# A change to a kernel

A Trainium2 kernel in raw Bass. Each change is traced through the code before it is run; then its result is given, and at the end why.

## The inputs

From the reference program:

~~~python
kernel_name = 'mk_conv_attn_hybrid_d4_conv_nchw128_r4_6cc230'
~~~

The reference program's inputs, by name, type and shape:

~~~text
x: float32 [32, 32, 16, 16]
L0_conv_g: float32 [32]
L0_conv_w_qkv: float32 [384, 32]
L0_conv_mem_kv: float32 [2, 4, 32, 4]
L0_conv_w_out: float32 [32, 128]
L0_conv_b_out: float32 [32]
L1_conv_weight_comp: float32 [32, 169]
L1_conv_kpe: float32 [1, 1, 51, 51]
L2_attn_v_matrix: float32 [4, 8, 1, 32, 32]
L2_attn_q_matrix: float32 [4, 8, 1, 32, 32]
L2_ffn_router_w: float32 [32, 8]
L2_ffn_router_b: float32 [8]
L2_ffn_expert_w: float32 [8, 32, 32]
L2_ffn_expert_b: float32 [8, 32]
L3_attn_Wq: float32 [32, 32]
L3_attn_bq: float32 [32]
L3_attn_Wk: float32 [32, 32]
L3_attn_bk: float32 [32]
L3_attn_Wv: float32 [32, 32]
L3_attn_bv: float32 [32]
L3_attn_Wu: float32 [32, 64]
L3_attn_bu: float32 [64]
L3_attn_pos_w: float32 [1023]
L3_attn_ln_gamma: float32 [64]
L3_attn_ln_beta: float32 [64]
L3_attn_Wf: float32 [64, 32]
L3_attn_bf: float32 [32]
L3_ffn_ffn_w1: float32 [33, 19, 32, 128]
L3_ffn_ffn_b1: float32 [33, 19, 128]
L3_ffn_ffn_w2: float32 [33, 19, 128, 32]
L3_ffn_ffn_b2: float32 [33, 19, 32]
L3_ffn_wq: float32 [33, 19, 32, 32]
L3_ffn_wk: float32 [33, 19, 32, 32]
L3_ffn_wv: float32 [33, 19, 32, 32]
L3_ffn_wo: float32 [33, 19, 32, 32]
L3_ffn_attn_mask: bool [33, 19]
L3_ffn_ffn_mask: bool [33, 19]
~~~

## The kernel

This version passes the check below. Parts that the changes do not touch are left out, as marked.

~~~python
import concourse.bass as bass
import numpy as np
from concourse import mybir
from contextlib import ExitStack
F32 = mybir.dt.float32
BF16 = mybir.dt.bfloat16
I32 = mybir.dt.int32
ALU = mybir.AluOpType
ACT = mybir.ActivationFunctionType
AXX = mybir.AxisListType.X
B, C, H, W = 32, 32, 16, 16
N = H * W
J, G = 4, 8
S = N // 128
COLS = G * N
CH = 512
NCH = COLS // CH
# ... lines 18 to 21 left out
KS, CONV_P = 51, 13
R = H - 1
# ... lines 24 to 27 left out
E = 8
AH, AHD = 4, 8
NB, NOPS, HID = 33, 19, 128
EARLY = 128 + 2 * 23 * W + 384 + C + MEM + 128 + B + 2 + CONV_P ** 2
LASTING = 3 * 128 + AH * 32 + 32 + E + J + E + 2 * C + 9 + 7 * 128 + J * E + NOPS + NB + 1 + AH
# ... lines 33 to 35 left out
def gather_squares(pe, m, bank, sq, g, first, final):
    for q in range(QN):
        mm = pe.matmul(m.ps[32 * q:32 * q + 32, bank, 0:NQ], m.gather[:, g, :],
                       sq[:, g * N + q * NQ:g * N + (q + 1) * NQ], start=first, stop=final)
# ... lines 40 to 43 left out
    for bank, g0, g1 in SPREAD_SETS:
# ... lines 45 to 51 left out
    bank, g0, g1 = SPREAD_SETS[k // BANKS_FREE]
    at = (2 * k - g0) * NQ
# ... lines 54 to 56 left out
def token_norm(m, sem, name, parts, outs, eps, mean_w, gamma=None, ready=None):
# ... lines 58 to 60 left out
    squared = sem(name + "_squared")
# ... lines 62 to 67 left out
    ps = m.ps
# ... lines 69 to 71 left out
    def run_pe(pe):
# ... lines 73 to 78 left out
        for k in range(NCH):
            pe.wait_ge(squared, n * (k + 1))
# ... lines 81 to 100 left out
    def run_act(act):
        for k in range(NCH):
            for i in range(n):
                act.wait_ge(centred, n * k + i + 1)
                act.activation(ch(sq[i], k), ch(outs[i], k), ACT.Square).then_inc(squared, 1)
# ... lines 106 to 157 left out
def linear_attention(nc, m, sem):
    ps = m.ps
    UN = G // 2 * J
    LAG = 8
    ek, ekt, vt, qt, qf = m.r0, m.r1, m.r2, m.r3, m.r0
    xn = m.tmpA
    squared = sem("la_squared")
# ... lines 165 to 200 left out
    order = [("k", u) for u in range(UN)] + [(p, u) for u in range(UN) for p in ("q", "v")]
    def bank_free(eng, w):
        if w >= 4:
            p, u = order[w - 4]
# ... lines 205 to 217 left out
    with nc.Block() as block:
        @block.tensor
        def _(pe):
            for k in range(NCH):
                pe.wait_ge(squared, k + 1)
# ... lines 223 to 229 left out
            def project(w):
                p, u = order[w]
                j, g = unit(u)
                rows = slice(32 * j, 32 * j + 32)
                bank_free(pe, w)
                if p == "k":
                    mm = pe.matmul(ps[:, w % 4, :], m.wqkv[rows, 128:256], xn[rows, g * N:(g + 2) * N],
# ... lines 237 to 262 left out
            for w in range(3 * UN + LAG):
# ... lines 264 to 273 left out
                if w >= UN + LAG and (w - UN - LAG) % 2 == 0:
                    transposes("q", (w - UN - LAG) // 2)
# ... lines 276 to 306 left out
        def _(dve):
# ... lines 308 to 332 left out
            dve.tensor_tensor(m.em[:, :].rearrange("p (b m) -> p b m", m=MEM),
                              m.memk[:, None, :].broadcast_to([128, B, MEM]),
                              m.knegmax[:, :, None].broadcast_to([128, B, MEM]), ALU.add).then_inc(memshift_done, 1)
# ... lines 336 to 342 left out
            for u in range(UN):
# ... lines 344 to 349 left out
                dve.tensor_tensor(q, p, by_head(m.qmax[:, st]).unsqueeze(3).broadcast_to([128, J, HEADS, DH]),
# ... lines 351 to 365 left out
            for q in range(B // 4):
                dve.wait_ge(ctx_ready, q + 1)
                dve.tensor_tensor(m.ct[:, 4 * q:4 * q + 4, :], ps[:, q % 4, :].rearrange("p (b d) -> p b d", b=4),
                                  m.blkone[:, None, :].broadcast_to([128, 4, 128]), ALU.mult).then_inc(ctx_copied, 1)
            dve.wait_ge(memsum, 4)
            dve.wait_ge(w2_ready, 1)
            dve.tensor_tensor(m.w2[:, :, :], ps[:, 4:6, :].rearrange("p a (b c) -> p (a b) c", c=C),
                              m.ksum[:, :, None].broadcast_to([128, B, C]), ALU.mult).then_inc(w2_scaled, 1)
# ... lines 374 to 379 left out
        def _(act):
            for k in range(NCH):
                c = slice(k * CH, (k + 1) * CH)
                act.activation(m.tmpB[:, c], m.z[:, c], ACT.Square).then_inc(squared, 1)
# ... lines 384 to 421 left out
        def _(sp):
# ... lines 423 to 426 left out
            for half, dst in enumerate((m.bl, m.br)):
# ... lines 428 to 432 left out
        def _(pool):
            pool.wait_ge(w_scaled, 1)
            for i, at in enumerate((2 * 128, 0)):
                pool.tensor_tensor(m.wvq[:, i, :].rearrange("p (j n) -> p j n", j=J),
                                   m.wqkv[:, at:at + 128].unsqueeze(1).broadcast_to([128, J, 128]),
                                   m.blkone[:, 0:128:C].unsqueeze(2).broadcast_to([128, J, 128]),
                                   ALU.mult).then_inc(wvq_made, 1)
            wc = m.wcomp[:, :].rearrange("c (a b) -> c a b", a=CONV_P)
            for q, (lo, hi) in enumerate(CLASS_SPANS):
                n = hi - lo + 1
                pool.tensor_copy(m.wclass[:, :, R - hi:R - lo + 1],
                                 wc[:, CLASS0:CLASS0 + CLASSES, CLASS0 + q:CLASS0 + q + 1]
                                 .broadcast_to([C, CLASSES, n])).then_inc(classes, 1)
            pool.tensor_tensor(m.memv_b[:, :, :], m.memv[:, None, :].broadcast_to([128, B, 128]),
                               m.memmask[:, :, None].broadcast_to([128, B, 128]), ALU.mult).then_inc(memv_masked, 1)
            for u in range(UN):
                q = tile(qt, u).rearrange("p j (h d) -> p j h d", h=HEADS)
                pool.wait_ge(qinv_ready, u + 1)
                pool.tensor_tensor(q, q, by_head(m.qinv[:, 16 * u:16 * u + 16]).unsqueeze(3)
                                   .broadcast_to([128, J, HEADS, DH]), ALU.mult).then_inc(qnorm_done, 1)
def peripheral_convolution(nc, m, sem, d):
    ps = m.ps
# ... lines 455 to 554 left out
def linear_transformer(nc, m, sem):
    ps = m.ps
# ... lines 557 to 588 left out
    def spread(dve, dst, src):
        return dve.tensor_tensor(dst.rearrange("p g (j c) -> p g j c", j=J),
                                 src.unsqueeze(2).broadcast_to([128, GH, J, 32]),
                                 m.blkone[:, :].rearrange("p (j c) -> p j c", j=J).unsqueeze(1)
                                 .broadcast_to([128, GH, J, 32]), ALU.mult)
    norm = token_norm(m, sem, "ln1", [m.x], [m.z], EPS_T, m.blkmean)
    with nc.Block() as block:
# ... lines 596 to 661 left out
        def _(dve):
            norm.dve(dve)
            for hf in HALVES:
                dve.wait_ge(g_ready[hf], 1)
                dve.tensor_tensor(half(gbd, hf), by_batch(ps[:, 5 + 2 * hf, :]),
                                  m.blkone[:, None, :].broadcast_to([128, GH, 128]), ALU.mult).then_inc(g_masked[hf], 1)
            for L in range(LAYERS):
                for hf in HALVES:
# ... lines 670 to 672 left out
                    dve.scalar_tensor_tensor(half(m.amat, hf), by_batch(bank_mw(hf)), 1.0 / (N * ZHEADS),
                                             m.ident32[:, None, :].broadcast_to([128, GH, 32]),
# ... lines 675 to 709 left out
def mixture_of_experts(nc, m, sem):
    ps = m.ps
# ... lines 712 to 730 left out
    with nc.Block() as block:
# ... lines 732 to 782 left out
        def _(dve):
# ... lines 784 to 793 left out
            dve.wait_ge(logits_ready, 1)
            step(dve.tensor_tensor(l, lots(ps[:, 0, :]), m.rb[:, None, :].broadcast_to(bc), ALU.add))
            step(dve.tensor_reduce(st[:, 0, :], l, AXX, ALU.max))
            rank = m.rank[:, None, :].broadcast_to(bc)
            step(dve.tensor_tensor(l, l, st[:, 0, :].unsqueeze(2).broadcast_to(bc), ALU.subtract))
            step(dve.scalar_tensor_tensor(k, l, 0.0, rank, ALU.is_ge, ALU.mult))
            step(dve.tensor_reduce(st[:, 1, :], k, AXX, ALU.max))
            step(dve.tensor_tensor(one, k, st[:, 1, :].unsqueeze(2).broadcast_to(bc), ALU.is_equal))
            step(dve.scalar_tensor_tensor(k, one, -3.0e38, l, ALU.mult, ALU.add))
            step(dve.tensor_reduce(st[:, 3, :], k, AXX, ALU.max))
            step(dve.tensor_tensor(k, k, st[:, 3, :].unsqueeze(2).broadcast_to(bc), ALU.is_ge))
            step(dve.tensor_tensor(k, k, rank, ALU.mult))
            step(dve.tensor_reduce(st[:, 1, :], k, AXX, ALU.max))
            step(dve.tensor_tensor(sel, k, st[:, 1, :].unsqueeze(2).broadcast_to(bc), ALU.is_equal))
            step(dve.tensor_tensor(sel, sel, one, ALU.add))
            dve.wait_ge(exp_done, 1)
            step(dve.tensor_tensor(sel, sel, lots(m.elg), ALU.mult))
            step(dve.tensor_reduce(st[:, 1, :], sel, AXX, ALU.add))
            step(dve.reciprocal(st[:, 2, :], st[:, 1, :]))
            step(dve.tensor_tensor(sel, sel, st[:, 2, :].unsqueeze(2).broadcast_to(bc), ALU.mult))
            g4 = m.sel2[:, :].rearrange("p (t e) -> p t e", t=G * S)
            r4 = m.key[:, :].rearrange("p (t e) -> p t e", t=G * S)
            dve.tensor_copy(m.gparts[:, :, 0, :], g4).then_inc(parts_made, 1)
            dve.wait_ge(parts_made, 2)
            step(dve.tensor_tensor(r4, g4, m.gparts[:, :, 0, :], ALU.subtract))
            dve.tensor_copy(m.gparts[:, :, 1, :], r4).then_inc(parts_made, 1)
            dve.wait_ge(parts_made, 3)
            step(dve.tensor_tensor(r4, r4, m.gparts[:, :, 1, :], ALU.subtract))
            dve.tensor_copy(m.gparts[:, :, 2, :], r4).then_inc(parts_made, 1)
            dve.wait_ge(repeated, 16 * J * 4)
            for w in range(NW):
                k, grp, j = steps_of[w]
                dve.wait_ge(gate_ready, w + 1)
                if w >= GZ and w % J == 0:
                    dve.wait_ge(out_ready, (w - GZ) // J + 1)
                dve.tensor_tensor(m.gz[:, w % GZ, :], m.zrep[:, j, k * CH:(k + 1) * CH], ps[:, w % GATE_BANKS, :],
                                  ALU.mult).then_inc(gated, 1)
                if w % E == E - 1 and k >= 1:
                    add(dve, k - 1)
            add(dve, NCH - 1)
        @block.scalar
        def _(act):
            norm.act(act)
            act.wait_ge(steps, 3)
            act.activation(m.elg[:, :], m.lg[:, :], ACT.Exp).then_inc(exp_done, 1)
            gt_ps = ps[:, 1:3, :].rearrange("p a n -> p (a n)").bitcast(BF16)
            for h in range(2):
                act.wait_ge(gt_ready, h + 1)
                act.activation(m.gt[:, h * 1024:(h + 1) * 1024], gt_ps[:, h * 1024:(h + 1) * 1024],
                               ACT.Copy).then_inc(gt_copied, 1)
        @block.gpsimd
        def _(pool):
            pool.memset(m.gparts[:, :, 3, :], 0.0).then_inc(parts_made, 1)
def squared_attention(nc, m, sem):
    ps = m.ps
    z = m.z
    vm = m.vm
    vtok = m.tmpA
    exact = [m.tmpB, m.rstd]
    q, k_ = exact
    projected = sem("sa_projected")
    silu_done = sem("sa_silu_done")
    q_masked = sem("sa_q_masked")
    v_ready = sem("sa_v_ready")
    v_biased = sem("sa_v_biased")
    v_done = sem("sa_v_done")
    v_masked = sem("sa_v_masked")
    scores_ready = sem("sa_scores_ready")
    causal_done = sem("sa_causal_done")
    below_squared = sem("sa_below_squared")
    diag_squared = [sem("sa_diag_squared_v"), sem("sa_diag_squared_p")]
    act_done = sem("sa_act_done")
    pv_ready = sem("sa_pv_ready")
    pv_copied = sem("sa_pv_copied")
    order = [(g, h, jp) for g in range(G) for h in range(AH) for jp in range(2)]
    NU = len(order)
    UG = NU // G
    SLOTS = 8
    LAG = 6
    def rows_of(j):
        return slice(32 * j, 32 * j + 32)
    def diagonal(u):
        return m.att[:, u % SLOTS, :, :].rearrange("p k (d n) -> p k d n", n=128)[:, :, 0::2, :]
    norm = token_norm(m, sem, "ln3", [m.x], [m.z], EPS_T, m.blkmean)
    with nc.Block() as block:
        @block.tensor
        def _(pe):
            norm.pe(pe)
            for x in range(2):
                for k in range(NCH):
                    if x == 0:
                        pe.wait_ge(norm.done, max(k + 1, BANKS_FREE))
                    pe.matmul(ps[:, NCH * x + k, :], m.wqkbd[:, x, :], z[:, k * CH:(k + 1) * CH],
                              start=True, stop=True).then_inc(projected, 1)
            for t in range(G * S):
                if t % 4 == 0:
                    pe.wait_ge(silu_done, NCH + t // 4 + 1)
                mm = pe.matmul(ps[:, NCH + t // 4, (t % 4) * 128:(t % 4) * 128 + 128], z[:, t * 128:(t + 1) * 128],
# ... lines 892 to 913 stand in the diff
                    pe.matmul(ps[:, 6 + g % 2, N:2 * N], vtok[:, (2 * g + s) * 128:(2 * g + s + 1) * 128],
                              m.relt[:, s, :], start=(s == 0), stop=(s == S - 1))
            def values(u0):
                g, h, _ = order[u0]
                if u0 % UG == 0:
                    if g == 0:
                        pe.wait_ge(v_biased, NCH)
                    if g >= 2:
                        pe.wait_ge(pv_copied, g - 1)
                    position(g)
                    pe.wait_ge(v_masked, g + 1)
                pe.wait_ge(act_done, u0 + 2)
                for s in range(S):
                    at = 0 if s == 0 else N
                    for k in range(2):
                        for u in (u0, u0 + 1):
                            j = 2 * order[u][2] + k
                            mm = pe.matmul(ps[rows_of(j), 6 + g % 2, s * 128:N], vm[:, (2 * g + s) * J + j, h, :],
                                           m.att[:, u % SLOTS, k, at:at + N - s * 128],
                                           start=(h == 0 and s == 0), stop=(h == AH - 1 and s == S - 1))
                            if k == 1 and s == S - 1:
                                mm.then_inc(pv_ready, 1)
# ... lines 936 to 942 stand in the diff
        def _(dve):
            norm.dve(dve)
            def mask_queries(k, h):
                if h == 0:
                    dve.wait_ge(silu_done, k + 1)
                c = slice(k * CH, (k + 1) * CH)
                dve.tensor_scalar(m.qm[:, h, c], q[:, c], m.hcol[:, h:h + 1], None, ALU.mult).then_inc(q_masked, 1)
            def copy_out(g):
                dve.wait_ge(pv_ready, UG * (g + 1))
                dve.tensor_copy(m.sapa[:, :, g * N:(g + 1) * N],
                                ps[:, 6 + g % 2, :].rearrange("p (i n) -> p i n", i=2)).then_inc(pv_copied, 1)
            for k in range(2):
                for h in range(AH):
                    mask_queries(k, h)
            for k in range(NCH):
                dve.wait_ge(v_ready, k + 1)
                dve.tensor_tensor(vtok[:, k * CH:(k + 1) * CH].rearrange("p (a d) -> p a d", d=32),
                                  ps[:, NCH + k, :].rearrange("p (a d) -> p a d", d=32),
                                  m.bv[:, None, :].broadcast_to([128, 16, 32]), ALU.add).then_inc(v_biased, 1)
            for u in range(NU):
                dve.wait_ge(scores_ready, u + 1)
                if u >= SLOTS:
                    dve.wait_ge(pv_ready, u - SLOTS + 1)
                dve.tensor_tensor(diagonal(u),
                                  ps[:, 2 * (u % 3):2 * (u % 3) + 2, :]
                                  .rearrange("p k (d n) -> p k d n", n=128)[:, :, 0:3:2, :],
                                  m.causal[:, None, None, :].broadcast_to([128, 2, 2, 128]),
                                  ALU.mult).then_inc(causal_done, 1)
                if u % 2:
                    dve.wait_ge(causal_done, u)
                    dve.tensor_tensor(diagonal(u - 1), diagonal(u - 1), diagonal(u - 1),
                                      ALU.mult).then_inc(diag_squared[0], 1)
                if 2 <= u < 2 + 2 * AH:
                    mask_queries(2 + (u - 2) // AH, (u - 2) % AH)
                if u % UG == UG - 1 and u > UG:
                    copy_out(u // UG - 1)
            copy_out(G - 1)
        @block.scalar
        def _(act):
            norm.act(act)
            for x in range(2):
                for k in range(NCH):
                    c = slice(k * CH, (k + 1) * CH)
                    act.wait_ge(projected, NCH * x + k + 1)
                    act.activation(exact[x][:, c], ps[:, NCH * x + k, :], ACT.Silu,
                                   bias=m.bqk[:, x:x + 1]).then_inc(silu_done, 1)
            def silu_values(k):
                c = slice(k * CH, (k + 1) * CH)
                act.wait_ge(v_biased, k + 1)
                act.activation(vtok[:, c], vtok[:, c], ACT.Silu).then_inc(v_done, 1)
            def silu(u):
                a = m.att[:, u % SLOTS, :, :].rearrange("p k n -> p (k n)")
                act.wait_ge(diag_squared[u % 2], u // 2 + 1)
                act.wait_ge(below_squared, u + 1)
                act.activation(a, a, ACT.Silu, scale=1.0 / AHD).then_inc(act_done, 1)
            silu_values(0)
            for u in range(NU):
                act.wait_ge(causal_done, u + 1)
                act.activation(m.att[:, u % SLOTS, :, 128:N], ps[:, 2 * (u % 3):2 * (u % 3) + 2, 128:N],
                               ACT.Square).then_inc(below_squared, 1)
                if u >= 2:
                    silu(u - 2)
                if 2 <= u <= NCH:
                    silu_values(u - 1)
            silu(NU - 2)
            silu(NU - 1)
        @block.gpsimd
        def _(pool):
            def mask_values(g):
                if g % 2 == 0:
                    pool.wait_ge(v_done, g // 2 + 1)
                t = slice(S * J * g, S * J * (g + 1))
                pool.tensor_tensor(vm[:, t, :, :], vtok[:, 2 * g * 128:2 * (g + 1) * 128]
                                   .rearrange("p (t d) -> p t d", d=32).unsqueeze(2).broadcast_to([128, S * J, AH, 32]),
                                   m.headmask[:, None, :, :].broadcast_to([128, S * J, AH, 32]),
                                   ALU.mult).then_inc(v_masked, 1)
            mask_values(0)
            for u in range(1, NU, 2):
                pool.wait_ge(causal_done, u + 1)
                pool.tensor_tensor(diagonal(u), diagonal(u), diagonal(u), ALU.mult).then_inc(diag_squared[1], 1)
                if u % UG == 3 and u // UG < G - 1:
                    mask_values(u // UG + 1)
    gamma = [(m.gam[:, i:i + 1], m.bet[:, i:i + 1]) for i in range(2)]
    norm = token_norm(m, sem, "sa_norm", [m.sa, m.pa], [m.sa, m.pa], EPS_A, m.blkmean64, gamma)
    u_ready = sem("sa_u_ready")
    gated = sem("sa_gated")
    f_ready = sem("sa_f_ready")
    relu_done = sem("sa_relu_done")
    summed = sem("sa_summed")
    both = ((1, m.pa), (0, m.sa))
    last_norm = token_norm(m, sem, "ln4", [m.x], [m.h], EPS_T, m.blkmean,
                           ready=lambda eng, k: eng.wait_ge(summed, NCH + k + 1))
    with nc.Block() as block:
        @block.tensor
        def _(pe):
            norm.pe(pe)
            for w, (i, _) in enumerate(both):
                pe.wait_ge(norm.done, 2 * BANKS_FREE if w == 0 else 2 * NCH)
                for k in range(NCH):
                    pe.matmul(ps[:, 4 * w + k, :], m.wubd[:, i, :], z[:, k * CH:(k + 1) * CH],
                              start=True, stop=True).then_inc(u_ready, 1)
            for k in range(NCH):
                pe.wait_ge(gated, NCH + k + 1)
                for i, part in enumerate((m.sa, m.pa)):
                    mm = pe.matmul(ps[:, k, :], m.wfbd[:, i, :], part[:, k * CH:(k + 1) * CH],
                                   start=(i == 0), stop=(i == 1))
                mm.then_inc(f_ready, 1)
            last_norm.pe(pe)
        @block.vector
        def _(dve):
            norm.dve(dve)
            for w, (i, part) in enumerate(both):
                for k in range(NCH):
                    c = slice(k * CH, (k + 1) * CH)
                    dve.wait_ge(norm.shifted, 2 * k + i + 1)
                    dve.wait_ge(u_ready, NCH * w + k + 1)
                    dve.scalar_tensor_tensor(part[:, c], ps[:, 4 * w + k, :], m.bu[:, i:i + 1], part[:, c],
                                             ALU.add, ALU.mult).then_inc(gated, 1)
            for k in range(NCH):
                c = slice(k * CH, (k + 1) * CH)
                dve.tensor_tensor(m.x[:, c], m.x[:, c], z[:, c], ALU.add).then_inc(summed, 1)
            for k in range(NCH):
                c = slice(k * CH, (k + 1) * CH)
                dve.wait_ge(relu_done, k + 1)
                dve.wait_ge(summed, k + 1)
                dve.tensor_tensor(m.x[:, c], m.x[:, c], m.tmpB[:, c], ALU.add).then_inc(summed, 1)
            last_norm.dve(dve)
        @block.scalar
        def _(act):
            norm.act(act)
            for k in range(NCH):
                act.wait_ge(f_ready, k + 1)
                act.activation(m.tmpB[:, k * CH:(k + 1) * CH], ps[:, k, :], ACT.Relu,
                               bias=m.bf[:, 0:1]).then_inc(relu_done, 1)
            last_norm.act(act)
def routed_blocks(nc, m, sem):
    ps = m.ps
    h = m.h
    TOP = 64
    ut, htok, y0 = m.tmpA, m.tmpB, m.y0
    NU = 2 * G
    go = {e: sem("rb_go_" + e) for e in ("sp", "pe", "act")}
    go_dve = sem("rb_go_dve")
    settled = sem("rb_settled")
    matrices = sem("rb_matrices")
    dve_through = sem("rb_dve_through")
    cleared = sem("rb_cleared")
    probed = sem("rb_probed")
    loaded = sem("rb_loaded")
    NLOAD = 3
    up_loaded = sem("rb_up_loaded")
    mats_ready = sem("rb_mats_ready")
    mats_masked = sem("rb_mats_masked")
    u_ready = sem("rb_u_ready")
    u_copied = sem("rb_u_copied")
    ht_ready = sem("rb_ht_ready")
# ... lines 1099 to 1106 left out
    pv_ready = sem("rb_pv_ready")
# ... lines 1108 to 1118 left out
    per_block = [loaded, up_loaded, matrices, mats_ready, mats_masked, u_ready, u_copied, ht_ready, ht_copied, s_ready, max_done, negated,
                 exp_done, t_ready, t_copied_a, t_copied_v, pv_ready, inv_done, y0_done, y_ready, y_copied,
# ... lines 1121 to 1127 left out
    with nc.Block() as block:
        @block.sync
        def _(sp):
            regs = registers(sp, "sp")
            state(sp, go["sp"], regs)
            with sp.While(lambda: sp.snap(regs[0]) < NB):
# ... lines 1134 to 1137 left out
                sp.dma_start(m.w1[:, :], row(m.d_w1).broadcast_to([J, C, HID])).then_inc(up_loaded, 16)
                sp.dma_start(m.wsm[:, :, :].rearrange("d k (j c) -> d k j c", j=J),
                             row(m.d_small)[0].rearrange("d (k c) -> d k c", k=4)[:, :, None, :]
                             .broadcast_to([C, 4, J, C])).then_inc(matrices, 16)
                sp.dma_start(m.w2f[:, :], row(m.d_w2)[0]).then_inc(loaded, 16)
                sp.dma_start(m.b1[:, :], row(m.d_b1)[0]).then_inc(loaded, 16)
                sp.dma_start(m.b2[:, :], row(m.d_b2).broadcast_to([J, C, 1])).then_inc(loaded, 16)
                state(sp, go["sp"], regs)
        @block.tensor
        def _(pe):
# ... lines 1148 to 1152 left out
            def attention():
# ... lines 1154 to 1159 left out
                for i, (a, b) in enumerate(((0, 1), (2, 3))):
# ... lines 1161 to 1167 left out
                def scores(u):
                    g, jp = divmod(u, 2)
                    if u == 0:
                        pe.wait_ge(ht_copied, NCH)
                    if u % 4 == 0:
                        pe.wait_ge(u_copied, u // 4 + 1)
                    if u >= 2:
                        pe.wait_ge(exp_done, 4 * (u - 1))
                    for s in range(S):
                        for i in range(2):
                            rows = slice(32 * (2 * jp + i), 32 * (2 * jp + i) + 32)
                            mm = pe.matmul(ps[:, 2 * (u % 2) + i, s * N:(s + 1) * N],
                                           ut[rows, g * N + s * 128:g * N + (s + 1) * 128],
                                           h[rows, g * N:(g + 1) * N], start=True, stop=True)
                    mm.then_inc(s_ready, 1)
# ... lines 1183 to 1196 left out
                def values(u):
                    g, jp = divmod(u, 2)
                    if jp == 0 and g >= 2:
                        pe.wait_ge(y0_done, g - 1)
                    pe.wait_ge(t_copied_a, u + 1)
                    pe.wait_ge(t_copied_v, u + 1)
                    for part in range(2):
                        for s in range(S):
                            t = 2 * g + s
                            for i in range(2):
                                j = 2 * jp + i
                                rows = slice(32 * j, 32 * j + 32)
                                lhsT = htok[:, t * 128 + 32 * j:t * 128 + 32 * j + 32] if part == 0 else m.ones32[:, :]
                                mm = pe.matmul(ps[rows, 6 + g % 2, part * N:(part + 1) * N], lhsT,
                                               m.ext[:, u % 2, (2 * i + s) * N:(2 * i + s + 1) * N],
                                               start=(s == 0), stop=(s == S - 1))
                    mm.then_inc(pv_ready, 1)
                scores(0)
                scores(1)
                for u in range(NU):
                    transposes(u)
                    if u + 2 < NU:
                        scores(u + 2)
                    if u >= 1:
                        values(u - 1)
                values(NU - 1)
# ... lines 1223 to 1227 left out
            def feed_forward():
                pe.wait_ge(up_loaded, 16)
                def up(w):
                    k, j = divmod(w, J)
                    rows = slice(32 * j, 32 * j + 32)
                    if w >= 6:
                        pe.wait_ge(relu_a if w % 2 == 0 else relu_v, (w - 6) // 2 + 1)
                    pe.matmul(ps[:, w % 6, :], m.w1[rows, :], h[rows, k * CH:(k + 1) * CH],
# ... lines 1236 to 1266 left out
        def _(act):
# ... lines 1268 to 1279 left out
            def attention():
# ... lines 1281 to 1283 left out
                def copy_transposed(u):
                    act.wait_ge(t_ready, u + 1)
                    if u >= 2:
                        act.wait_ge(pv_ready, u - 1)
# ... lines 1288 to 1290 left out
                for u in range(NU):
# ... lines 1292 to 1302 left out
                copy_transposed(NU - 1)
# ... lines 1304 to 1338 left out
        def _(dve):
            regs = registers(dve, "dve")
            def choose():
# ... lines 1342 to 1356 left out
                step(dve.tensor_tensor(m.cprod[:, :, :], m.codes[:, :, :],
                                       one[:, None, :].broadcast_to([1, NB + 1, NOPS]), ALU.mult))
# ... lines 1359 to 1373 left out
                for x in list(go.values()) + [go_dve]:
                    dve.sem_inc(x, 1)
            def attention():
# ... lines 1377 to 1383 left out
                def copy_transposed(u):
                    dve.wait_ge(t_ready, u + 1)
                    if u >= 2:
                        dve.wait_ge(pv_ready, u - 1)
                    dve.tensor_copy(m.ext[:, u % 2, 2 * N:4 * N], ps[:, 5, :]).then_inc(t_copied_v, 1)
                def normalise(g):
                    dve.wait_ge(pv_ready, 2 * (g + 1))
# ... lines 1391 to 1394 left out
                for u in range(NU):
# ... lines 1396 to 1429 left out
                    dve.nop()
                choose()
                state(dve, go_dve, regs)
    with nc.Block() as block:
        @block.vector
        def _(dve):
            for k in range(NCH):
                c = slice(k * CH, (k + 1) * CH)
                dve.tensor_tensor(m.x[:, c], m.x[:, c], h[:, c], ALU.add).then_inc(added, 1)
        @block.sync
        def _(sp):
            stored = sem("rb_stored")
            for k in range(NCH):
                sp.wait_ge(added, k + 1)
                sp.dma_start(m.d_out.rearrange("(g j) c n -> (j c) g n", j=J)[:, 2 * k:2 * k + 2, :],
                             m.x[:, k * CH:(k + 1) * CH].rearrange("p (g n) -> p g n", g=2)).then_inc(stored, 16)
            sp.wait_ge(stored, 16 * NCH)
def place(nc, m, ctx):
    def sb(name, shape, dt=F32):
        return ctx.enter_context(nc.sbuf_tensor(name, shape, dt))
    m.ps = ctx.enter_context(nc.psum_tensor("ps", [128, 8, CH], F32))
    R_ = sb("R", [128, 4 * B * N])
    P_ = sb("P", [128, 2 * COLS])
    Q_ = sb("Q", [128, 2 * COLS])
    m.x = sb("x", [128, COLS])
    m.z = sb("z", [128, COLS])
    m.tmpA = sb("tmpA", [128, COLS])
    m.tmpB, m.rstd = Q_[:, 0:COLS], Q_[:, COLS:2 * COLS]
    def view(at, names, dims, dt=F32, base=R_):
        size = 1
        for d in dims:
            size *= d
        t = base[:, at:at + (size // 2 if dt == BF16 else size)]
        if dt != F32:
            t = t.bitcast(dt)
        if len(dims) == 1:
            return t
        letters = "abcde"[:len(dims)]
        kw = {letters[i]: dims[i] for i in range(1, len(dims))}
        return t.rearrange(f"p ({' '.join(letters)}) -> p {' '.join(letters)}", **kw)
    r = B * N
    m.r0, m.r1, m.r2, m.r3 = (view(i * r, "", [B, N]) for i in range(4))
    m.memv_b = view(0, "", [B, 128], base=P_)
    m.wvq = view(COLS + 1024, "", [2, 512], base=Q_)
    m.ct = view(0, "", [B, 128], base=Q_)
    m.big = view(0, "", [S, H, CH])
    m.co = view(3 * r + 4608, "", [C // 4, N])
    at = 2 * r
    m.qv = view(at, "", [LAYERS * ZHEADS * (128 + 32)])
    m.qbd = view(at, "", [LAYERS, ZHEADS, 128]); at += LAYERS * ZHEADS * 128
    m.vt4 = view(at, "", [LAYERS * ZHEADS * 32]); at += LAYERS * ZHEADS * 32
    m.gbd = view(at, "", [G, 128]); at += G * 128
    m.abd = view(at, "", [G, 128]); at += G * 128
    m.pmat = view(at, "", [G, ZHEADS * 32]); at += G * ZHEADS * 32
    m.amat = view(at, "", [G, 32]); at += G * 32
    m.wt = view(at, "", [G, 32]); at += G * 32
    m.rmat = view(at, "", [G, 32]); at += G * 32
    at = 3 * r + COLS + 1024
    m.ew4 = view(at, "", [E // 4, C])
    m.zrep = view(r, "", [J, COLS])
    m.sele = view(3 * r + 4608 + COLS, "", [E, 128], BF16)
    at = 0
    nl = G * S * J * E
    m.lg = view(at, "", [nl]); at += nl
    m.elg = view(at, "", [nl]); at += nl
    m.key = view(at, "", [nl]); at += nl
    m.one1 = view(at, "", [nl]); at += nl
    m.sel2 = view(at, "", [nl]); at += nl
    m.gparts = view(at, "", [G * S, 4, 32], BF16); at += G * S * 64
    m.stat = view(at, "", [4, G * S * J]); at += 4 * G * S * J
    m.gt = view(at, "", [COLS], BF16); at += COLS // 2
    m.gz = view(2 * r, "", [8, CH])
    m.vm = view(2 * r, "", [G * S * J, AH, 32])
    m.qm = view(0, "", [AH, COLS])
    m.att = view(3 * r, "", [8, 2, 3 * 128])
    m.y0 = view(3 * r + 8 * 768, "", [COLS])
    m.sapa = view(r, "", [2, COLS])
    m.sa, m.pa = m.sapa[:, 0, :], m.sapa[:, 1, :]
    m.h = view(0, "", [COLS])
    m.ex = view(2 * r, "", [2, 4 * N])
    m.ext = view(2 * r + 8 * N, "", [2, 4 * N])
    m.z1 = view(2 * r - 8 * CH, "", [8, CH])
    def packed(t, dims_of):
        out, at = [], 0
        for dims in dims_of:
            out.append(view(at, "", dims, base=t))
            at += int(np.prod(dims))
        assert at == t.shape[1]
        return out
    m.early = sb("early", [128, EARLY])
    (m.exchange, m.ol, m.orr, m.wqkv, m.wo, m.memk, m.memv, m.memmask, m.gcol, m.bout, wcomp) = packed(
        m.early, [[128], [23 * W], [23 * W], [384], [C], [MEM], [128], [B], [1], [1], [CONV_P * CONV_P]])
    m.wcomp = wcomp[0:C]
    m.lasting = sb("lasting", [128, LASTING])
    (m.ident, m.blkone, m.causal, m.headmask, m.ident32, m.rank, m.jmask, m.rb, m.ebrep, m.bv, m.gam,
     m.bet, m.bu, m.bf, m.bqk, m.wqkbd, m.wvbd, m.rwbd, m.wubd, m.wfbd, revop, revstep, m.hcol) = packed(
        m.lasting, [[128], [128], [128], [AH, 32], [32], [E], [J], [E], [C], [C], [2], [2], [2], [1], [2],
                    [2, 128], [128], [J * E], [2, 128], [2, 128], [NOPS], [NB + 1], [AH]])
    m.revop, m.revstep = revop[0:1], revstep[0:1]
    m.gather = sb("gather", [128, G, B])
    m.scatter = sb("scatter", [128, G, 128])
    m.identb = sb("identb", [128, 128], BF16)
    m.blkmean = sb("blkmean", [128, 128])
    m.blkmean64 = sb("blkmean64", [128, 128])
    m.sele32 = view(3 * r + 7168, "", [E, 128])
    m.ones32 = sb("ones32", [128, 32])
    m.eps = sb("eps", [128, 2])
    m.gs = sb("gs", [128, 1])
    m.small = sb("small", [128, 4])
    m.bst = sb("bst", [128, 6 * G])
    m.bag = sb("bag", [128, 2 * G])
    m.std8 = sb("std8", [128, G])
    m.inv8 = sb("inv8", [128, G])
    m.kmax = sb("kmax", [128, B])
    m.knegmax = sb("knegmax", [128, B])
    m.ksum = sb("ksum", [128, B])
    m.memsum = sb("memsum", [128, B])
    m.em = m.blkmean
    m.emt = m.blkmean64
    m.qmax, m.qsum, m.qinv = (m.z[:, i * 256:(i + 1) * 256] for i in range(3))
    m.w2 = view(0, "", [B, C], base=P_)
    m.wclass = view(COLS + 512, "", [CLASSES, 2 * R + 1], base=Q_)[0:C]
    m.bl = view(3 * r, "", [C, W])
    m.br = view(3 * r + CH, "", [C, W])
    m.bparts = (view(0, "", [3, CH], BF16, base=P_), view(3 * r + 3200, "", [3, CH], BF16))
    m.onehot = (view(3 * r + 3200 + 768, "", [23 * W], BF16), view(3 * r + 3200 + 768 + 192, "", [23 * W], BF16))
    m.kmat = view(2 * CH, "", [S, N], base=P_)
    m.ebpart = sb("ebpart", [128, 3, C], BF16)
    m.ebbd = sb("ebbd", [128, 3, 128], BF16)
    m.relt = sb("relt", [128, S, N])
    m.kmat_rev = m.relt
    m.wsm = view(COLS + 12 * N + 6 * CH + 2 * N + 1280, "", [4, 128])[0:C]
    m.w1 = view(0, "", [HID], base=m.early)
    m.w2f = view(128, "", [C], base=m.early)
    m.b1 = sb("b1", [128, 1])
    m.b2 = sb("b2", [128, 1])
    m.sabd = view(COLS + 12 * N + 6 * CH + 2 * N + 1024, "", [128])
    m.vobd = view(COLS + 12 * N + 6 * CH + 2 * N + 1152, "", [128])
    m.mx = view(160, "", [2 * G, 2 * S], base=m.early)
    m.negmx = view(224, "", [2 * G, 2 * S], base=m.early)
    m.rd = view(COLS + 12 * N + 6 * CH, "", [2, N])
    m.state = sb("state", [1, 4], I32)
    m.ckey = sb("ckey", [1, NOPS])
    m.cone = sb("cone", [1, NOPS])
    m.code = sb("code", [1, NB + 1])
    m.cand = sb("cand", [1, NB + 1])
    m.ahead = sb("ahead", [1, NB + 1])
    m.codes = view(COLS + 1024, "", [NB + 1, NOPS], base=P_)[0:1]
    m.cprod = view(COLS + 12 * N + 6 * CH + 2 * N, "", [NB + 1, NOPS])[0:1]
    m.masks = view(3 * r + 1792, "", [2, NB * NOPS], I32)[0:1]
# ... lines 1580 to 1583 left out
def toeplitz_rows(tensor_ap, first, row_step, dims):
    return bass.AP(tensor=tensor_ap.tensor, offset=tensor_ap.offset + first, ap=[[row_step, dims[0]]] + dims[1])
def load_first(nc, m, sem, d):
    x_loaded = [sem(f"ld_x_loaded_{k}") for k in range(NCH)]
    set_up = sem("ld_set_up")
    def start_sp(sp):
# ... lines 1590 to 1593 left out
        for s in range(S):
            for y in range(H // S):
                first = KS // 2 - R
                src = toeplitz_rows(d.kpe, (first + y + (S - 1 - s) * (H // S)) * KS + first, 1,
# ... lines 1598 to 1613 left out
def load_second(nc, m, sem, d):
# ... lines 1615 to 1623 left out
    def first_parts(act):
        for s, t in enumerate((m.ol, m.orr)):
# ... lines 1626 to 1642 left out
def prepare(dve, m, made):
# ... lines 1644 to 1653 left out
    for i in range(3):
        step(dve.tensor_copy(m.ebpart[:, i, :], m.ebrep[:, :]))
        step(dve.tensor_tensor(m.ebrep[:, :], m.ebrep[:, :], m.ebpart[:, i, :], ALU.subtract))
        step(dve.tensor_tensor(m.ebbd[:, i, :].rearrange("p (j c) -> p j c", j=J),
                               m.ebpart[:, i, None, :].broadcast_to([128, J, C]),
                               m.jmask[:, :, None].broadcast_to([128, J, C]), ALU.mult))
    step(dve.tensor_copy(m.sele[:, :, :], m.sele32[:, :, :]))
    step(dve.tensor_copy(m.wt[:, :, :], m.ident32[:, None, :].broadcast_to([128, G, 32])))
# ... lines 1662 to 1710 left out
def constants():
# ... lines 1712 to 1714 left out
    out = {"ident": np.eye(128, dtype=f),
           "blkone": (p[:, None] // 32 == p[None, :] // 32).astype(f),
           "causal": (p[:, None] <= p[None, :]).astype(f),
# ... lines 1718 to 1720 left out
           "rank": np.broadcast_to(np.arange(E, 0, -1), (128, E)).astype(f),
           "hcol": (p[:, None] % 32 // AHD == np.arange(AH)[None, :]).astype(f),
# ... lines 1723 to 1734 left out
    out["headmask"] = np.broadcast_to(np.arange(32)[None, :] // AHD == np.arange(AH)[:, None],
                                      (128, AH, 32)).astype(f)
    for name, first, lo in (("ol", 0, -R), ("orr", 1, -R + 8)):
        t = np.zeros((8, 16, 23, 16), f)
        for q in range(8):
            a, b = CLASS_SPANS[first + q]
# ... lines 1741 to 1744 left out
def kernel(**inputs):
# ... lines 1746 to 1752 left out
    def diagonal(t):
        out = np.zeros((J, C, J, t.shape[1]), t.dtype)
        for j in range(J):
            out[j, :, j] = t
        return out.reshape(128, -1)
    def rows(t, n=128):
# ... lines 1759 to 1769 left out
    lasting = [c["ident"], c["blkone"], c["causal"], c["headmask"].reshape(128, -1), c["ident32"], c["rank"],
               c["jmask"], rows(a["L2_ffn_router_b"]), np.tile(eb, (128 // E, 1)), rows(a["L3_attn_bv"]),
# ... lines 1772 to 1774 left out
               diagonal(a["L3_attn_Wq"]), diagonal(a["L3_attn_Wk"]), diagonal(a["L3_attn_Wv"]),
               diagonal(a["L2_ffn_router_w"]), diagonal(wu[:, :C]), diagonal(wu[:, C:]), diagonal(wf[:C]),
               diagonal(wf[C:]), rows(c["revop"]), rows(c["revstep"]), c["hcol"]]
    z_mats = [a["L2_attn_" + n].reshape(LAYERS * ZHEADS, 32, 32).transpose(0, 2, 1)
              for n in ("q_matrix", "v_matrix")]
    arrays = {
# ... lines 1781 to 1786 left out
        "qv": np.concatenate([diagonal(t) for t in z_mats[0]]
# ... lines 1788 to 1806 left out
~~~

## The check

Each version is built for the chip and then run in the instruction-level simulator with its race detector on. The run must end, and the outputs must be finite and agree with the reference within bounds. A version can fail by a data race, a semaphore race, a deadlock, NaN or inf, wrong values, a read of memory that it has not written, or a refusal by the build. The simulator fills memory that was never written with NaN and refuses most reads of bytes that still belong to an earlier tile.

## Change 1, to the kernel above

~~~diff
--- before.py
+++ after.py
@@ -892,22 +892,24 @@
                                m.wvbd[:, :], start=True, stop=True)
                 if t % 4 == 3:
                     mm.then_inc(v_ready, 1)
-            def scores(u):
-                g, h, jp = order[u]
-                if u % (2 * UG) == 0:
+            def scores(u0):
+                g, h, _ = order[u0]
+                if u0 % (2 * UG) == 0:
                     pe.wait_ge(q_masked, AH * (g // 2 + 1))
-                if u == 2:
+                if u0 == 2:
                     pe.wait_ge(v_biased, 2)
-                if u >= 3:
-                    pe.wait_ge(causal_done, u - 2)
-                    pe.wait_ge(below_squared, u - 2)
+                if u0 >= 2:
+                    pe.wait_ge(causal_done, u0 - 1)
+                    pe.wait_ge(below_squared, u0 - 1)
                 for s in range(S):
                     at = g * N + s * 128
-                    for k in range(2):
-                        rows = rows_of(2 * jp + k)
-                        mm = pe.matmul(ps[:, 2 * (u % 3) + k, s * N:N + s * 128], k_[rows, at:at + 128],
-                                       m.qm[rows, h, at:(g + 1) * N], start=True, stop=True)
-                mm.then_inc(scores_ready, 1)
+                    for u in (u0, u0 + 1):
+                        for k in range(2):
+                            rows = rows_of(2 * order[u][2] + k)
+                            mm = pe.matmul(ps[:, 2 * (u % 3) + k, s * N:N + s * 128], k_[rows, at:at + 128],
+                                           m.qm[rows, h, at:(g + 1) * N], start=True, stop=True)
+                        if s == S - 1:
+                            mm.then_inc(scores_ready, 1)
             def position(g):
                 pe.wait_ge(v_done, g // 2 + 1)
                 for s in range(S):
@@ -936,7 +938,6 @@
             for u in range(0, NU + LAG, 2):
                 if u < NU:
                     scores(u)
-                    scores(u + 1)
                 if u >= LAG:
                     values(u - LAG)
         @block.vector
~~~

### Trace

1. The diff, in order.
 - Hunk 1, signature and first waits: `scores(u)` becomes `scores(u0)` for an even `u0`, covering units u0 and u0+1. The `q_masked` and `v_biased` conditions test `u0`.
 - Hunk 1, reuse waits: `u >= 3` with value `u - 2` becomes `u0 >= 2` with value `u0 - 1`, on `causal_done` and `below_squared`.
 - Hunk 1, matmul loops: order becomes s, then unit, then k. Touched are PSUM banks `2 * (u % 3) + k` (0 to 5), `k_` and `m.qm`. The increment of `scores_ready` moves inside, under `s == S - 1`.
 - Hunk 2: the second call `scores(u + 1)` goes.

2. Constants. COLS = 8·256 = 2048, CH = 512, NCH = 4, S = 2, UG = 4·2 = 8, NU = 64, SLOTS = 8, LAG = 6. `order` has jp innermost, so u0 has jp = 0 and u0+1 has jp = 1, with the same g and h. Using `h` and `at` from u0 for both units is therefore exact: u0 = 30 gives (3,3,0) and unit 31 gives (3,3,1).

3. Shapes. For s = 0 the output is columns 0:256, and the moving operand `at:(g+1)*N` is 256 wide. For s = 1 the output is 256:384, 128 wide, and the moving operand is also 128 wide. The stationary slice has 128 columns and 32 rows. Row start `32*(2*jp+k)` is 0 and 32 for u0, 64 and 96 for u0+1. Both operands use the same `rows`. Every matmul is the same as before; only the order changes.

4. Bank reuse. Does the joined wait cover both units? Unit u0 takes the pair last held by u0−3, and unit u0+1 the pair of u0−2. The later of these needs `causal_done >= u0 - 1`, and that is the new value.
 - u0 = 0: units 0 and 1 use banks 0-1 and 2-3, with no earlier score.
 - u0 = 2: unit 2 uses banks 4-5, unit 3 banks 0-1 (unit 0). Waits are for 1 and 1, so unit 0 has been read.
 - u0 = 4: unit 4 uses banks 2-3 (unit 1), unit 5 banks 4-5 (unit 2). Waits are for 3: units 0 to 2.
 - u0 = 32: pairs 2 and 0, from units 29 and 30. Wait 31 covers unit 30.
 - u0 = 62: pairs 2 and 0, from units 59 and 60. Wait 61 covers unit 60.
 Both readers of a pair are named: the vector multiply reads columns 0:128 and 256:384 and increments `causal_done`; the scalar `ACT.Square` reads 128:256 and increments `below_squared`. Each semaphore rises once per unit from a single strict-FIFO engine, so the count names the unit.

5. Could the engines collide in a bank while the pair is being written? While u0 and u0+1 are written, the only unread unit left is u0−1, whose pair is the third one: for u0 = 4, unit 3 in banks 0-1 against writes in 2-5. After u0's increment the vector engine may read banks 2-3 while the tensor engine still writes unit 5's s = 1 in banks 4-5. Those are different banks, so no collision arises.

6. Row tiles. The Trainium skill's PSUM page says that two TensorE writes from different row tiles of one tiling mode into one bank and quadrant at the same time collide. Consecutive matmuls now come from row tiles 0, 32, 64, 96. For u0 = 0 they write banks 0, 1, 2, 3; for u0 = 2, banks 4, 5, 0, 1. Then s = 1 repeats that map, so each bank sees one row tile within a call. Across calls, bank 0 passes from row 0 (unit 0) to row 64 (unit 3), and unit 0 finished before `causal_done` could reach 1. `values` writes banks 6 and 7 only.

7. `start=True` at s = 1 now comes three matmuls after s = 0 in the same bank. It clears written-bits of the bank, not data, and nothing accumulates there: each score group is a single matmul. Columns 0:256 survive.

8. Does the increment cover all four matmuls of a unit? The body is `if s == S - 1: mm.then_inc(scores_ready, 1)` at the level of the unit loop, after the k loop, so `mm` is (s=1, k=1) of that unit. The other three of the unit were issued before it. The Trainium skill's TensorE page says matmuls complete in program order, even across row tiles. Value u0+1 thus means unit u0 is whole, and u0+2 means unit u0+1 is whole. There are two increments per call and 32 calls, 64 in total, matching the vector wait `u + 1` up to 64. All come from one engine, so no wait can be met by a different increment.

9. First use of banks that held projections.
 - Banks 0-3 held the x = 0 projections, read by the scalar Silu. The tensor queue has already passed `silu_done >= 8` at t = 12, so those reads are finished, and `k_` is fully written too.
 - Banks 4-5 held value projections 0 and 1, read by the vector bias-add. `u0 == 2` is hit by the even loop, so `v_biased >= 2` stands before unit 2.
 - Unit 3 needs no more than the reuse wait in step 4.

10. `q_masked`: tested at u0 = 0, 16, 32, 48, with values 4, 8, 12, 16. The vector engine makes 8 before its loop and 8 more during u = 2 to 9. At u0 = 32 chunk 2 is required, which was made by u = 5. All multiples of 16 are even, so none is skipped. `m.qm` for g is in chunk g//2, hence covered.

11. Deadlock? Unit u0 now waits for u0−2 to be read before it can start; earlier only its partner did. Can u0−2 be read without units u0 or u0+1?
 - Vector unit u0−2 needs `scores_ready` u0−1, issued in the previous call, and for slots `pv_ready >= u0 - 9`. Calls up to `values(u0-8)` have been issued, giving u0−6.
 - Scalar `below_squared` for u0−2 comes before `silu(u0-4)`, but after `silu(u0-5)`. That needs `diag_squared` of odd unit u0−5, made by the gpsimd queue after `causal_done` u0−4. Fine.
 - `silu_values(u-1)` for u = 2 to 4 needs `v_biased`, all produced before the vector loop.
 - `copy_out(0)` follows vector unit 15 and wants `pv_ready` 8. Scores(18) waits for causal 17; `values(10)` was issued at u = 16, so 12 is reachable.
 - `values(16)`, at u = 22, wants `pv_copied` 1, produced after vector unit 15.
 - `values(u0-6)` wants `act_done` u0−4, i.e. `silu(u0-5)`, run in scalar iteration u0−3, whose scores already exist.
 No cycle.

12. The removed block: `scores(u + 1)` took along only its waits on `u - 2`, now the value `u0 - 1`. `order[u0 + 1]` at u0 = 62 is index 63, in range. The loop's drain trips u = 64, 66, 68 only call `values(58)`, `values(60)`, `values(62)`. `m.att` slots are guarded on the vector side by lines not changed.

13. Weighing. No fault was found. The riskiest new access is unit u0+1 overwriting the pair of unit u0−2 from inside the joint call; `pe.wait_ge(causal_done, u0 - 1)` and its `below_squared` twin close it. Interleaved row tiles stay in distinct banks, and completion order covers the increment. The forecast is that the version passes.

Verdict before the run: it passes the check (chance of passing: 96 in 100).

### Result

The version passed the check. It also gave the right result on a Trainium2 chip.

## Why change 1 passed

A near version failed with a data race:

~~~text
PsumBankConflict: PSUM bank conflict (core 0): PE WRITE(ps) and the earlier PE WRITE(ps) both use PSUM bank 0, partitions 0-31, and nothing orders them: the earlier instruction is PE instruction #1204 and engine PE is only synchronized with PE instructions through #1187. PSUM collision: two Tensor Engine matmuls from different row tiles (stationary operands at SBUF partitions 0 and 32, tiling mode 32x128) write the same PSUM bank quadrant (partitions 0-127 and 0-127) without ordering. The PE array runs different row tiles of one tiling mode concurrently; on trn2 this is NRT error 1004 (PSUM_COLLISION) at 4 or more fp32 columns per matmul and silently wrong sums at 1-2 columns.
[cut]
~~~

From that version to this one (the hunks that bear on the fault; 6 others are left out):

~~~diff
--- before.py
+++ after.py
@@ -866,16 +866,13 @@
     pv_ready = sem("sa_pv_ready")
     pv_copied = sem("sa_pv_copied")
-    order = [(g, h) for g in range(G) for h in range(AH)]
+    order = [(g, h, jp) for g in range(G) for h in range(AH) for jp in range(2)]
     NU = len(order)
     UG = NU // G
-    SLOTS = 5
-    LAG = 3
-    BLOCKS = ((0, 0), (1, 1), (0, 1))
+    SLOTS = 8
+    LAG = 6
     def rows_of(j):
         return slice(32 * j, 32 * j + 32)
-    def banks(u, first, end):
-        return ps[:, 3 * (u % 2) + first:3 * (u % 2) + end, :]
-    def diagonal(u, d):
-        return m.att[:, u % SLOTS, d, :]
+    def diagonal(u):
+        return m.att[:, u % SLOTS, :, :].rearrange("p k (d n) -> p k d n", n=128)[:, :, 0::2, :]
     norm = token_norm(m, sem, "ln3", [m.x], [m.z], EPS_T, m.blkmean)
     with nc.Block() as block:
@@ -896,21 +893,22 @@
                 if t % 4 == 3:
                     mm.then_inc(v_ready, 1)
-            def scores(u):
-                g, h = order[u]
-                if u % (2 * UG) == 0:
+            def scores(u0):
+                g, h, _ = order[u0]
+                if u0 % (2 * UG) == 0:
                     pe.wait_ge(q_masked, AH * (g // 2 + 1))
-                if u == 1:
+                if u0 == 2:
                     pe.wait_ge(v_biased, 2)
-                if u >= 2:
-                    pe.wait_ge(causal_done, u - 1)
-                    pe.wait_ge(below_squared, u - 1)
-                for i in range(J):
-                    for at, (mb, nb) in enumerate(BLOCKS):
-                        j = (i + at) % J
-                        keys, queries = g * N + mb * 128, g * N + nb * 128
-                        mm = pe.matmul(ps[:, 3 * (u % 2) + at, j * 128:(j + 1) * 128],
-                                       k_[rows_of(j), keys:keys + 128], m.qm[rows_of(j), h, queries:queries + 128],
-                                       start=True, stop=True)
-                mm.then_inc(scores_ready, 1)
+                if u0 >= 2:
+                    pe.wait_ge(causal_done, u0 - 1)
+                    pe.wait_ge(below_squared, u0 - 1)
+                for s in range(S):
+                    at = g * N + s * 128
+                    for u in (u0, u0 + 1):
+                        for k in range(2):
+                            rows = rows_of(2 * order[u][2] + k)
+                            mm = pe.matmul(ps[:, 2 * (u % 3) + k, s * N:N + s * 128], k_[rows, at:at + 128],
+                                           m.qm[rows, h, at:(g + 1) * N], start=True, stop=True)
+                        if s == S - 1:
+                            mm.then_inc(scores_ready, 1)
             def position(g):
                 pe.wait_ge(v_done, g // 2 + 1)
~~~

The likeliest place to break was two row tiles meeting in one PSUM bank, since the joint call interleaves stationary operands at partitions 0, 32, 64 and 96. The line that keeps them apart is `ps[:, 2 * (u % 3) + k, s * N:N + s * 128]` with `rows_of(2 * order[u][2] + k)`: within a call each (unit, k) has its own bank, and both values of s repeat the same row tile there. When a bank changes row tile between calls, as bank 0 does from row 0 (unit 0) to row 64 (unit 3), `pe.wait_ge(causal_done, u0 - 1)` comes between; that count needs the vector engine to have read the earlier unit.

The near version picked the bank by block and rotated the row tile: `ps[:, 3 * (u % 2) + at, ...]` with `j = (i + at) % J`. In an even unit bank 0 gets j = 0 at i = 0 and j = 1 at i = 1, with no wait inside the unit. The message names bank 0 and stationary partitions 0 and 32; the pair is likely those two matmuls. The rule, in both the message and the Trainium skill's PSUM page, is that different row tiles may not write one bank quadrant at the same time. The near version on a chip: not run.

The trace in hindsight. Step 6 decided it: one row tile per bank within a call, and a wait before the tile changes. Step 4 supplies the wait values, and recounting units 3, 30, 31, 32, 33 and 62 confirms them.

False: step 7, "three matmuls after s = 0 in the same bank"; three lie between, so it is the fourth after. Its conclusion stands, since each score group is a single matmul.

Step 11 left out the `v_masked` wait. It closes too: group g's mask follows Pool unit 8(g-1)+3, well before `values(8g)`.

The passes in the simulator and on the chip settle the doubts about interleaved row tiles in separate banks and about the increment on each unit's last matmul.

To carry over. When small-K matmuls of one tiling mode from different row tiles are interleaved, list bank and stationary start partition for each one: a bank quadrant should see a single row tile until a wait that covers the earlier matmul, such as a wait on its reader, or an explicit drain stands where the tile changes.
